# A change to a kernel

A Trainium2 kernel in raw Bass. Each change is traced through the code before it is run; then its result is given, and at the end why.

## The inputs

From the reference program:

~~~python
kernel_name = 'mk_lm_tower_d1_tok_ids1024_r4_0f86dd'
~~~

The reference program's inputs, by name, type and shape:

~~~text
x: int32 [2, 2048]
L0_tok_weight: float32 [256, 50257]
L0_tok_bias: float32 [256]
L0_attn_norm_g: float32 [256]
L0_attn_norm_b: float32 [256]
L0_attn_Wq: float32 [256, 1024]
L0_attn_Wkv: float32 [256, 2048]
L0_attn_q_scale: float32 [64]
L0_attn_k_scale: float32 [64]
L0_attn_null_kv: float32 [16, 4, 64]
L0_attn_Wout: float32 [1024, 256]
L0_ffn_gate_w: float32 [8, 256]
L0_ffn_lb_bias: float32 [8]
L0_ffn_w1: float32 [8, 256, 256]
L0_ffn_w2: float32 [8, 256, 256]
L0_ffn_cfc: float32 [256, 256]
L0_ffn_cproj: float32 [256, 256]
~~~

## The kernel

This version passes the check below. Parts that the changes do not touch are left out, as marked.

~~~python
import concourse.bass as bass
from concourse import mybir
from contextlib import ExitStack
def lm_tower_kernel(nc, x, table, tok_bias, norm_g, norm_b, Wq, Wkv, q_scale, k_scale, null_kv, Wout,
                    gate_w, lb_bias, w1, w2, cfc, cproj, out):
    fp32, fp16, bf16 = mybir.dt.float32, mybir.dt.float16, mybir.dt.bfloat16
    i32, u32 = mybir.dt.int32, mybir.dt.uint32
    ALU = mybir.AluOpType
    ACT = mybir.ActivationFunctionType
    AX = mybir.AxisListType
    NB, N = x.shape
    V, D = table.shape
    DH = q_scale.shape[0]
    H = Wq.shape[1] // DH
    NN = null_kv.shape[1] // 2
    E, HF = w1.shape[0], w1.shape[2]
    C = D // 128
    FC = HF // 128
    T = N // 128
    G = 4
    GW = G * 128
    NG = T // G
    NP = H // 2
    NK = N + NN
    TK = T + 1
    PG = T // 2 + 1
    EA = E + 1
    PAIRS = NB * NP
# ... lines 29 to 33 left out
    ROW = 64
    blocks = []
    for ig in range(NG):
        for jt in range(G * ig + G + 1):
            rows = 128 if jt < G * ig + G else NN
# ... lines 39 to 44 stand in the diff
        widths = [512] * a + ([256, 258] if it % G == G - 1 else [128 * (it % G) + 128 + NN])
        k0 = 0
        for c, w in enumerate(widths):
            units.append((it, c, k0, w, c == len(widths) - 1))
            k0 += w
    UNITS = len(units)
# ... lines 51 to 57 stand in the diff
            s = t0 + step * e
            at(s, "embed", b, e)
            at(s + 1.0, "root1", b, e)
            at(s + 2.0, "norm1", b, e)
            at(s + 3.4, "root2", b, e)
            at(s + 4.4, "norm2", b, e)
            for u in (2 * e, 2 * e + 1):
                at(s + 5.4 + 0.8 * (u % 2), "turn_x", b, u)
                at(s + 6.0 + 0.8 * (u % 2), "store_x", b, u)
    def project(t, t0):
        at(t0 - 60, "load_proj", t)
        at(t0 + 40, "load_out", t)
        for s in range(TK):
            s0 = t0 + 1 + 2.1 * s
            at(s0, "proj", t, s)
            at(s0 + 0.8, "square", t, s)
            at(s0 + 1.4, "ssq", t, s)
            at(s0 + 1.5, "inv_norm", t, s)
            at(s0 + 3.0, "unit", t, s)
            at(s0 + 3.1, "scale_k", t, s)
            if s == 0:
                at(s0 + 3.2, "null_v", t)
            if s % 2 == 1 or s == T:
                g = s // 2
                at(s0 + 4.2, "high", t, g)
                at(s0 + 4.9, "low", t, g)
                at(s0 + 5.8, "turn", t, g)
                at(s0 + 6.6, "keep", t, g)
                at(s0 + 6.7, "copy_low", t, g)
        at(t0 + 39.5, "q_rows", t, 0)
        at(t0 + 60, "q_rows", t, 1)
    def maxima(t, hd, t0, span):
        for n in range(UNITS):
            s0 = t0 + 0.2 + n * span / UNITS
            at(s0, "scores_a", t, hd, n)
            at(s0 + 0.5, "max", t, hd, n)
        at(t0 + span + 0.4, "shift", t, hd)
        at(t0 + span + 1.4, "turn_shift", t, hd)
        at(t0 + span + 1.9, "keep_shift", t, hd)
        at(t0 + span + 2.0, "put_shift", t, hd)
    def attend(t, t0):
# ... lines 99 to 109 stand in the diff
    def gate(b, t0, step):
        for e in range(T // 2):
            s = t0 + step * e
            at(s, "norm3", b, e)
            at(s + 1.0, "root3", b, e)
            at(s + 2.0, "norm_y", b, e)
            for u in (2 * e, 2 * e + 1):
                at(s + 3.0 + 0.8 * (u % 2), "turn_y", b, u)
                at(s + 3.6 + 0.8 * (u % 2), "store_y", b, u)
                at(s + 5.4 + 0.8 * (u % 2), "logits", b, u)
                at(s + 6.0 + 0.8 * (u % 2), "keep_l", b, u)
        at(t0 + step * T // 2 + 6, "sigmoid", b)
        at(t0 + step * T // 2 + 7, "route", b)
    def experts(b, t0):
        for m in range(EA * NG):
            s = t0 + 3 * m
            at(s, "first", b, m)
# ... lines 127 to 131 left out
            if m // NG == EA - 1:
                at(s + 4.2, "store", b, m % NG)
# ... lines 134 to 138 left out
    at(-146, "null_turn")
    at(-145, "null_keep")
    at(-144, "key_rows")
    for t in range(PAIRS):
        project(t, PAIR * (t - 1))
        maxima(t, 0, PAIR * t - BLKS + 1, 37)
        maxima(t, 1, PAIR * t, 38)
        attend(t, PAIR * t)
    for b in range(1, NB):
        for u in range(T):
            at(PAIR * (b * NP - 4) + BLKS + 3 + 2.4 * u, "gather", b, u)
        embed(b, PAIR * (b * NP - 2) + BLKS, 4.5)
    for b in range(NB - 1):
        gate(b, PAIR * (PAIRS - 1) + 2, 4.5)
    TAIL = PAIR * PAIRS + 14
    at(PAIR * (PAIRS - 1) + 1, "load_experts")
    gate(NB - 1, TAIL + 1, 4.5)
# ... lines 156 to 162 stand in the diff
            nth[kind] = nth.setdefault(kind, 0) + 1
            shared[(kind, which)] = (len(shared), nth[kind])
    shared_users = [(kind, count) for (kind, which), (_, count) in shared.items()]
    ctx = ExitStack()
    with ctx:
        def sb(name, shape, dt=fp32):
            return ctx.enter_context(nc.sbuf_tensor(name, shape, dt))
        def sem(name):
            return ctx.enter_context(nc.semaphore(name))
# ... lines 172 to 174 left out
        mask_a = sb("mask_a", [128, 128 + NN], bf16)
# ... lines 176 to 178 left out
        key_pos = sb("key_pos", [128, TK])
        btab = sb("btab", [128, H, TK])
        group_pos = sb("group_pos", [128, T])
        iota8 = sb("iota8", [128, E])
        bias_bc = sb("bias_bc", [128, D])
        g_col = sb("g_col", [128, C])
        b_col = sb("b_col", [128, C])
        scl = sb("scl", [128, 2, DH])
        lb_bc = sb("lb_bc", [128, E])
        gw = sb("gw", [128, C, E])
        null_k = sb("null_k", [H * NN, DH])
        null_sq = sb("null_sq", [H * NN, DH])
        null_n = sb("null_n", [H * NN, 1])
        null_blk = sb("null_blk", [H * NN, 2, DH], fp16)
        null_ka = sb("null_ka", [128, H * NN], fp16)
        idx = sb("idx", [128, NB, T], i32)
        h = sb("h", [128, NB, T, D])
        xT = sb("xT", [128, C, NK])
        xnT = sb("xnT", [128, C, N])
        xs = sb("xs", [128, 4, D])
        xn = sb("xn", [128, 4, D])
# ... lines 200 to 205 left out
        wqkv = sb("wqkv", [128, 2, C, 3 * 128])
        wo = sb("wo", [128, 2, 2, D + 1])
        sq = sb("sq", [128, 2, 256])
        ssq = sb("ssq", [128, 2, 4])
        nsq = sb("nsq", [128, 2, 4])
# ... lines 211 to 221 stand in the diff
        hid = arena[1][:, 2 * FC * GW:4 * FC * GW].rearrange("p (z f n) -> p z f n", z=2, f=FC)
        yT = [xT[:, :, 0:N], xnT[:, :, :]]
        mx = sb("mx", [128, T, SLOTS])
# ... lines 225 to 241 stand in the diff
        def bank(b):
            return ps[:, b, :]
        def bank16(b):
            return ps[:, b, :].bitcast(fp16)
        S0, O0, P0 = 2, 4, 6
# ... lines 247 to 267 left out
        wo_in = [sem(f"wo_in{i}") for i in range(2)]
        nv_in = [sem(f"nv_in{i}") for i in range(2)]
# ... lines 270 to 280 left out
        ta_done = sem("ta_done")
# ... lines 282 to 285 left out
        a_read = sem("a_read")
        max_ready = sem("max_ready")
        aug_ready = sem("aug_ready")
        aug_tr = sem("aug_tr")
        aug_kept = sem("aug_kept")
        aug_in = sem("aug_in")
        s_ready = sem("s_ready")
# ... lines 293 to 298 stand in the diff
        y_ready = sem("y_ready")
        yt_ready = sem("yt_ready")
        yt_out = sem("yt_out")
        gate_ready = sem("gate_ready")
        lg_ready = sem("lg_ready")
        ex_ready = sem("ex_ready")
        h1_ready = sem("h1_ready")
        relu_ready = sem("relu_ready")
        hid_ready = sem("hid_ready")
        h2_ready = sem("h2_ready")
# ... lines 309 to 315 stand in the diff
            if n > 0:
                eng.wait_ge(s, n)
        def batch_pair(t):
            return t // NP, t % NP
        block = ctx.enter_context(nc.Block())
        @block.sync
        def _(sp):
            with nc.allow_non_contiguous_dma(reason="token numbers"):
                sp.dma_start(idx[:, :, :], x.rearrange("b (t p) -> p b t", p=128)).then_inc(idx_in, 16)
            sp.dma_start(bias_bc[:, :], tok_bias.partition_broadcast(128)).then_inc(c_par, 16)
            with nc.allow_non_contiguous_dma(reason="small parameter columns"):
                sp.dma_start(g_col[:, :], norm_g.rearrange("(c p) -> p c", p=128)).then_inc(c_par, 16)
                sp.dma_start(b_col[:, :], norm_b.rearrange("(c p) -> p c", p=128)).then_inc(c_par, 16)
            sp.dma_start(scl[:, 0, :], q_scale.partition_broadcast(128)).then_inc(c_par, 16)
            sp.dma_start(scl[:, 1, :], k_scale.partition_broadcast(128)).then_inc(c_par, 16)
            sp.dma_start(lb_bc[:, :], lb_bias.partition_broadcast(128)).then_inc(c_par, 16)
            sp.dma_start(gw[:, :, :], gate_w.rearrange("(c p) e -> p c e", p=128)).then_inc(c_par, 16)
            nkv = null_kv.rearrange("h (n t) d -> (h n) t d", t=2)
            sp.dma_start(null_k[:, :], nkv[:, 0, :]).then_inc(c_par, 16)
            nv = null_kv.rearrange("(q a) (n t) d -> n q a t d", t=2, a=2)
            wq_v = Wq.rearrange("(c p) (n m) -> p c n m", p=128, m=128)
            wkv_v = Wkv.rearrange("(c p) (z n m) -> p c z n m", p=128, m=128, z=2)
            wo_v = Wout.rearrange("(n p) d -> n p d", p=128)
            def load_proj(t):
                p, r = t % NP, t % 2
                need(sp, proj_done, TK * (t - 1))
                sp.dma_start(wqkv[:, r, :, 0:128], wq_v[:, :, p, :]).then_inc(wqkv_in[r], 16)
                sp.dma_start(wqkv[:, r, :, 128:256], wkv_v[:, :, 0, p, :]).then_inc(wqkv_in[r], 16)
                sp.dma_start(wqkv[:, r, :, 256:384], wkv_v[:, :, 1, p, :]).then_inc(wqkv_in[r], 16)
            def load_out(t):
                p, r = t % NP, t % 2
                if t < 2:
# ... lines 348 to 358 stand in the diff
                if g == 0:
                    sp.wait_ge(nk_in, t + 1)
                if g < PG - 1:
                    col = slice(256 * g, 256 * g + 256)
                    sp.dma_start(low[r][0:DH, 0, :, col], stk[r][0:DH, 0, :, col]).then_inc(low_in, 16)
                else:
                    col = slice(N, NK)
                sp.dma_start(low[r][0:DH, 1, :, col], stk[r][DH:128, 1, :, col]).then_inc(low_in, 16)
            def put_shift(t, hd):
                k = 2 * t + hd
                sp.wait_ge(aug_kept, k + 1)
                sp.dma_start(low[t % 2][ROW:ROW + 1, 0, hd, 0:N],
                             augs[:, k % 2, :]).then_inc(aug_in, 16)
            def load_experts():
                sp.wait_ge(s_ready, PAIR * (PAIRS - 1))
                sp.wait_ge(pv_done, PAIR * (PAIRS - 1))
                sp.dma_start(w1s[:, 0:E, :, :], w1.rearrange("e (c p) f -> p e c f", p=128)).then_inc(e_par, 16)
                sp.dma_start(w2s[:, 0:E, :, :], w2.rearrange("e (c p) d -> p e c d", p=128)).then_inc(e_par, 16)
                sp.dma_start(w1s[:, E, :, :], cfc.rearrange("(c p) f -> p c f", p=128)).then_inc(e_par, 16)
                sp.dma_start(w2s[:, E, :, :], cproj.rearrange("(c p) d -> p c d", p=128)).then_inc(e_par, 16)
            def store(b, ig):
                sp.wait_ge(h2_added, 2 * (EA * NG * b + (EA - 1) * NG + ig + 1))
                sp.dma_start(out.rearrange("b (t p) d -> b p t d", p=128)[b, :, G * ig:G * ig + G, :],
                             h[:, b, G * ig:G * ig + G, :]).then_inc(stored, 16)
            for _, _, kind, which in plan:
# ... lines 384 to 397 left out
            sp.wait_ge(stored, 16 * NB * NG)
        @block.gpsimd
        def _(pool):
# ... lines 401 to 448 left out
            def null_root():
# ... lines 450 to 452 left out
                pool.tensor_tensor(null_n[:, :], null_n[:, :], minus_half[0:H * NN, 0:1], ALU.pow).then_inc(null_r_ready, 1)
            def root(k, b, e):
# ... lines 455 to 457 left out
                pool.tensor_tensor(var[:, k, b, us], mv[:, k, b, us, 1], eps[:, :], ALU.add).then_inc(var_eps[k], 1)
                pool.wait_ge(var_eps[k], n)
                pool.tensor_tensor(rstd[:, k, b, us], var[:, k, b, us], minus_half[:, 0:2], ALU.pow).then_inc(rstd_ready[k], 1)
            def inv_norm(t, s):
                n = TK * t + s
                rows, c0 = (128, 0) if s < T else (NN, 2)
                pool.wait_ge(ssq_ready, n + 1)
                pool.tensor_scalar(nsq[0:rows, s % 2, c0:4], ssq[0:rows, s % 2, c0:4], 1e-24, None, ALU.max).then_inc(nsq_ready, 1)
                pool.wait_ge(nsq_ready, n + 1)
                need(pool, qk_read, n - 1)
                pool.tensor_tensor(rnorm[0:rows, s % 2, c0:4], nsq[0:rows, s % 2, c0:4], minus_half[0:rows, c0:4], ALU.pow).then_inc(rnorm_ready, 1)
            def scale_k(t, s):
                g, rows = s // 2, 128 if s < T else NN
                k = tqk[0:rows, g % 2, 256 + 128 * (s % 2):384 + 128 * (s % 2)]
                pool.wait_ge(qk_read, TK * t + s + 1)
                pool.tensor_tensor(k, k, scl[0:rows, :, :].rearrange("p a d -> p (a d)"), ALU.mult).then_inc(scaled, 1)
            def q_rows_(t, hd):
                need(pool, s_ready, PAIR * (t - 1))
                pool.wait_ge(rnorm_ready, done["inv_norm"])
# ... lines 477 to 487 stand in the diff
                    gather_later(*which)
                elif kind == "null_root":
                    null_root()
                elif kind in ("root1", "root2", "root3"):
                    root(int(kind[4]) - 1, *which)
                elif kind == "inv_norm":
                    inv_norm(*which)
                elif kind == "scale_k":
# ... lines 496 to 502 stand in the diff
            def null_keep():
                act.wait_ge(null_turned, 1)
                nc.scalar.activation(null_ka[:, :], bank16(shared[("null_turn", ())][0] % 2)[:, 0:H * NN], ACT.Copy).then_inc(null_ready, 1)
            def store_x(b, u):
                src = bank(shared[("turn_x", (b, u))][0] % 2)
                act.wait_ge(xt_ready, T * b + u + 1)
                act.wait_ge(c_par, 16 * NPAR)
                nc.scalar.activation(xT[:, :, NN + 128 * u:NN + 128 * u + 128], src[:, 0:C * 128].rearrange("p (c n) -> p c n", c=C), ACT.Copy)
                for c in range(C):
                    last = nc.scalar.activation(xnT[:, c, 128 * u:128 * u + 128], src[:, (C + c) * 128:(C + c + 1) * 128], ACT.Identity,
                                                bias=b_col[:, c:c + 1], scale=g_col[:, c:c + 1])
                last.then_inc(xt_out, 1)
            def square(t, s):
                n = TK * t + s
                rows, c0 = (128, 0) if s < T else (NN, 128)
                act.wait_ge(proj_done, n + 1)
                need(act, ssq_ready, n - 1)
                nc.scalar.activation(sq[0:rows, s % 2, c0:256], bank(P0 + s % 2)[0:rows, c0:256], ACT.Square).then_inc(sq_ready, 1)
# ... lines 521 to 527 stand in the diff
                need(act, tr_done, PG * t + g - 1)
                if g < PG - 1:
                    nc.scalar.activation(blk[:, g % 2, :].rearrange("p (z e d) -> p z e d", z=2, d=DH)[:, :, 0:7:2, :],
                                         tqk[:, g % 2, :].rearrange("p (z e d) -> p z e d", z=2, d=DH), ACT.Copy).then_inc(hi_ready, 1)
                else:
                    nc.scalar.activation(blk[0:NN, g % 2, 512:768].rearrange("p (e z d) -> p e z d", z=2, d=DH)[:, :, 1, :],
                                         tqk[0:NN, g % 2, 256:384].rearrange("p (e d) -> p e d", d=DH), ACT.Copy).then_inc(hi_ready, 1)
            def keep(t, g):
                r = t % 2
                src = bank16(shared[("turn", (t, g))][0] % 2)
                act.wait_ge(tr_done, PG * t + g + 1)
                need(act, s_ready, PAIR * (t - 1))
                if g < PG - 1:
                    nc.scalar.activation(stk[r][:, :, :, 256 * g:256 * g + 256], src.rearrange("p (z a n) -> p z a n", z=2, a=2),
                                         ACT.Copy).then_inc(ta_done, 1)
                else:
                    nc.scalar.activation(stk[r][:, 1, :, N:NK], src[:, 512:1024].rearrange("p (a n) -> p a n", a=2)[:, :, 0:NN],
                                         ACT.Copy).then_inc(ta_done, 1)
                if g == 0:
                    p = t % NP
                    act.wait_ge(ta_done, PG * t + 1)
                    nc.scalar.activation(stk[r][:, 1, :, 0:NN], null_ka[:, 2 * NN * p:2 * NN * (p + 1)].rearrange("p (a n) -> p a n", a=2),
                                         ACT.Copy).then_inc(nk_in, 1)
            def exp(t, m):
                ig, jt, rows, c0 = blocks[m % BLKS]
                n, w = PAIR * t + m, GW - c0
# ... lines 554 to 567 stand in the diff
                                     bank(shared[("turn_y", (b, u))][0] % 2)[:, 0:C * 128].rearrange("p (c n) -> p c n", c=C),
                                     ACT.Copy).then_inc(yt_out, 1)
            def sigmoid(b):
                act.wait_ge(lg_ready, T * (b + 1))
                nc.scalar.activation(sig[:, :, :], lg[:, :, :], ACT.Exp, scale=-1.0).then_inc(ex_ready, 1)
            def relu_(b, m):
                n = EA * NG * b + m
                act.wait_ge(h1_ready, n + 1)
                need(act, hid_ready, n - 1)
                z = S0 + 2 * (n % 2)
                nc.scalar.activation(relu[:, n % 2, :, :], ps[:, z:z + FC, :], ACT.Relu).then_inc(relu_ready, 1)
            for _, _, kind, which in plan:
                if kind == "exp":
                    exp(*which)
                elif kind == "square":
                    square(*which)
                elif kind == "high":
                    high(*which)
                elif kind == "keep":
# ... lines 587 to 592 stand in the diff
                    store_y(*which)
                elif kind == "sigmoid":
                    sigmoid(*which)
                elif kind == "relu":
                    relu_(*which)
# ... lines 598 to 600 left out
        def _(dve):
            nd = [0]
            def step(ins):
                nd[0] += 1
                ins.then_inc(chain, 1)
# ... lines 606 to 616 stand in the diff
            nc.vector.memset(rl[:, :], 1.0).then_inc(c_dve, 1)
            dve.wait_ge(c_dve, 1)
            def stats_of(k, b, e, rows):
                got = [step(nc.vector.bn_stats(stats[:, (2 * k + u) % 4, :], rows[u])) for u in range(2)]
                for u in range(2):
# ... lines 622 to 624 left out
            def embed_(b, e):
# ... lines 626 to 628 left out
                link(nc.vector.tensor_tensor(h[:, b, us, :], h[:, b, us, :], bias_bc[:, :].unsqueeze(1).to_broadcast([128, 2, D]), ALU.add))
                stats_of(0, b, e, [h[:, b, 2 * e + u, :] for u in range(2)])
            def norm1(b, e):
                dve.wait_ge(rstd_ready[0], b * T // 2 + e + 1)
                need(dve, xt_ready, b * T + 2 * e - 2)
                for u in (2 * e, 2 * e + 1):
                    last = step(nc.vector.tensor_scalar(xs[:, u % 4, :], h[:, b, u, :], mv[:, 0, b, u, 0:1], rstd[:, 0, b, u:u + 1],
# ... lines 636 to 643 left out
            def null_sum():
                dve.wait_ge(null_sq_ready, 1)
                nc.vector.tensor_reduce(null_n[:, :], null_sq[:, :], AX.X, ALU.add).then_inc(null_n_ready, 1)
# ... lines 647 to 653 left out
            def key_rows():
                rows = low[0][ROW:ROW + 2, 1, 0, :]
                for i in range(2):
                    for hd in range(2):
                        if (i, hd) != (0, 0):
                            nc.vector.tensor_copy(low[i][ROW:ROW + 2, 1, hd, :], rows).then_inc(k_rows, 1)
            def ssq_(t, s):
                n = TK * t + s
                rows, c0 = (128, 0) if s < T else (NN, 2)
                dve.wait_ge(sq_ready, n + 1)
                need(dve, nsq_ready, n - 1)
                nc.vector.tensor_reduce(ssq[0:rows, s % 2, c0:4], sq[0:rows, s % 2, 64 * c0:256].rearrange("p (a d) -> p a d", d=DH),
                                        AX.X, ALU.add).then_inc(ssq_ready, 1)
            def unit(t, s):
                n, g = TK * t + s, s // 2
                rows, z0 = (128, 0) if s < T else (NN, 1)
# ... lines 670 to 677 left out
            def low_(t, g):
                dve.wait_ge(hi_ready, PG * t + g + 1)
                if g < PG - 1:
                    nc.vector.tensor_tensor(
                        blk[:, g % 2, DH:960].rearrange("p (z e d) -> p z e d", z=2, d=DH)[:, :, 0:7:2, :],
                        tqk[:, g % 2, :].rearrange("p (z e d) -> p z e d", z=2, d=DH),
                        blk[:, g % 2, :].rearrange("p (z e d) -> p z e d", z=2, d=DH)[:, :, 0:7:2, :],
                        ALU.subtract).then_inc(blk_ready, 1)
                else:
                    b2 = blk[0:NN, g % 2, 512:768].rearrange("p (e z d) -> p e z d", z=2, d=DH)
                    nc.vector.tensor_tensor(b2[:, :, 0, :], tqk[0:NN, g % 2, 256:384].rearrange("p (e d) -> p e d", d=DH),
                                            b2[:, :, 1, :], ALU.subtract).then_inc(blk_ready, 1)
            def max_(t, hd, n):
                it, c, k0, w, diag = units[n]
                k, count = shared[("scores_a", (t, hd, n))]
                dve.wait_ge(a_ready, count)
                if n == 0:
                    need(dve, max_ready, 2 * t + hd)
                nc.vector.tensor_reduce(mx[:, it, c:c + 1], bank(k % 2)[:, 0:w], AX.X, ALU.max).then_inc(a_read, 1)
            def shift(t, hd):
                k = 2 * t + hd
                dve.wait_ge(a_read, UNITS * (k + 1))
                nc.vector.tensor_reduce(rowmax[:, :], mx[:, :, :], AX.X, ALU.max).then_inc(max_ready, 1)
                dve.wait_ge(max_ready, k + 1)
                need(dve, aug_tr, k - 1)
                hh = 2 * (t % NP) + hd
                nc.vector.scalar_tensor_tensor(out=aug[:, k % 2, :], in0=group_pos[:, :], scalar=slopes[:, hh:hh + 1], in1=rowmax[:, :],
                                               op0=ALU.mult, op1=ALU.subtract).then_inc(aug_ready, 1)
            def keep_shift(t, hd):
                k = 2 * t + hd
# ... lines 708 to 713 stand in the diff
                src = bank(shared[("wout", (t, hd, ig, k))][0] % 2)
                dve.wait_ge(w_ready, n + 1)
                nc.vector.reciprocal(rl[:, n % 4:n % 4 + 1], src[:, D:D + 1]).then_inc(rl_ready, 1)
                dve.wait_ge(rl_ready, n + 1)
                need(dve, w_added, n - T + 1)
                nc.vector.scalar_tensor_tensor(out=h[:, b, it, :], in0=src[:, 0:D], scalar=rl[:, n % 4:n % 4 + 1],
                                               in1=h[:, b, it, :], op0=ALU.mult, op1=ALU.add).then_inc(w_added, 1)
            def norm3(b, e):
                need(dve, w_added, (b + 1) * NP * 2 * T)
                stats_of(2, b, e, [h[:, b, 2 * e + u, :] for u in range(2)])
            def norm_y(b, e):
                dve.wait_ge(rstd_ready[2], b * T // 2 + e + 1)
                dve.wait_ge(xt_ready, NB * T)
                need(dve, yt_ready, b * T + 2 * e - 2)
# ... lines 728 to 730 left out
            def keep_l(b, u):
                k, count = shared[("logits", (b, u))]
                dve.wait_ge(gate_ready, count)
                need(dve, ex_ready, b)
                nc.vector.tensor_copy(lg[:, u, :], bank(k % 2)[:, 0:E]).then_inc(lg_ready, 1)
            def route(b):
                dve.wait_ge(lg_ready, T * (b + 1))
                link(nc.vector.tensor_tensor(lgb[:, :, :], lg[:, :, :], lb_bc[:, :].unsqueeze(1).to_broadcast([128, T, E]), ALU.add))
                got = [step(nc.vector.max(top[:, u, :], lgb[:, u, :])) for u in range(T)]
                for u in range(T):
                    dve.wait_ge(chain, got[u])
                    last = step(nc.vector.max_index(topi[:, u, :], top[:, u, :], lgb[:, u, :]))
                dve.wait_ge(chain, last)
                link(nc.vector.tensor_copy(topf[:, :, :], topi[:, :, :]))
# ... lines 745 to 749 left out
                link(nc.vector.tensor_scalar(sig[:, :, :], sig[:, :, :], 1.0, None, ALU.add))
                link(nc.vector.reciprocal(sig[:, :, :], sig[:, :, :]))
                link(nc.vector.tensor_tensor(sig[:, :, :], sig[:, :, :], oh0[:, :, :], ALU.mult))
                link(nc.vector.tensor_reduce(wsum[:, :], sig[:, :, :], AX.X, ALU.add))
                link(nc.vector.tensor_scalar(wsum[:, :], wsum[:, :], 1e-6, None, ALU.add))
                link(nc.vector.reciprocal(wsum[:, :], wsum[:, :]))
                link(nc.vector.tensor_tensor(wmoe[:, b, :, 0:E], sig[:, :, :], wsum[:, :].unsqueeze(2).to_broadcast([128, T, E]), ALU.mult))
            def hidden(b, m):
                n = EA * NG * b + m
                dve.wait_ge(relu_ready, n + 1)
                need(dve, h2_ready, 2 * (n - 1))
                z = S0 + 2 * (n % 2)
                nc.vector.scalar_tensor_tensor(out=hid[:, n % 2, :, :], in0=ps[:, z:z + FC, :], scalar=0.0,
                                               in1=relu[:, n % 2, :, :], op0=ALU.max, op1=ALU.mult).then_inc(hid_ready, 1)
            def add_y(b, m, k):
                n = 2 * (EA * NG * b + m) + k
                e, ig = divmod(m, NG)
                dve.wait_ge(h2_ready, n + 1)
                need(dve, h2_added, n - 2 * NG + 1)
                for s in range(2):
                    u = G * ig + 2 * k + s
                    last = nc.vector.scalar_tensor_tensor(out=h[:, b, u, :], in0=bank(P0 + n % 2)[:, s * D:s * D + D],
                                                          scalar=wmoe[:, b, u, e:e + 1], in1=h[:, b, u, :], op0=ALU.mult, op1=ALU.add)
                last.then_inc(h2_added, 1)
            for _, _, kind, which in plan:
                if kind == "max":
                    max_(*which)
                elif kind == "shift":
                    shift(*which)
                elif kind == "keep_shift":
# ... lines 780 to 785 stand in the diff
                    unit(*which)
                elif kind == "low":
                    low_(*which)
                elif kind == "embed":
# ... lines 790 to 814 left out
        def _(pe):
            mm = nc.tensor.matmul
            tr = nc.tensor.transpose
            def shared_bank(kind, *which):
                k = shared[(kind, which)][0]
                if k >= 2:
                    before, count = shared_users[k - 2]
                    pe.wait_ge(RELEASE[before], count)
                return k % 2
            def null_turn():
# ... lines 825 to 827 left out
                tr(bank16(k)[:, 0:H * NN], null_blk[:, :, :].rearrange("p a d -> p (a d)"), ident16[0:H * NN, 0:H * NN]).then_inc(null_turned, 1)
            def turn_x(b, u):
# ... lines 830 to 836 left out
            def proj(t, s):
# ... lines 838 to 848 left out
                rows = 128 if s < T else NN
# ... lines 850 to 852 left out
            def turn(t, g):
# ... lines 854 to 869 left out
            def scores_a(t, hd, n):
# ... lines 871 to 881 left out
            def turn_shift(t, hd):
                pe.wait_ge(aug_ready, 2 * t + hd + 1)
                k = shared_bank("turn_shift", t, hd)
                tr(bank16(k)[0:T, 0:128], aug[:, (2 * t + hd) % 2, :], ident16[:, :]).then_inc(aug_tr, 1)
            def scores(t, m):
                hd, (ig, jt, rows, c0) = m // BLKS, blocks[m % BLKS]
                n, w = PAIR * t + m, GW - c0
                s, l = stk[t % 2], low[t % 2]
                if m % BLKS == 0:
                    pe.wait_ge(aug_in, 16 * (2 * t + hd + 1))
                    pe.wait_ge(ta_done, PG * (t + 1))
                    pe.wait_ge(nk_in, t + 1)
                need(pe, exp_done, n - 1)
                q = slice(GW * ig + c0, GW * ig + GW)
                j = slice(128 * jt, 128 * jt + rows)
                dst = bank(S0 + n % 2)
                m0 = 0 if jt > G * ig else NN
                diag = jt >= G * ig
                mm(dst[0:rows, 0:w], s[:, 1, hd, j], s[:, 0, hd, q], start=True, stop=False)
                last = mm(dst[0:rows, 0:w], l[0:ROW + 1, 1, hd, j], l[0:ROW + 1, 0, hd, q], start=False, stop=not diag)
                if diag:
                    mw = min(128 - m0, w)
                    last = mm(dst[0:rows, 0:mw], identb[0:rows, 0:rows], mask_b[0:rows, m0:m0 + mw], start=False, stop=True)
                last.then_inc(s_ready, 1)
            def values(t, m):
                hd, (ig, jt, rows, c0) = m // BLKS, blocks[m % BLKS]
                n, o = PAIR * t + m, (2 * t + m // BLKS) * NG + ig
                if m == 0:
                    pe.wait_ge(nv_in[t % 2], 16 * (t // 2 + 1))
# ... lines 911 to 923 stand in the diff
                mm(bank(z)[:, 0:D + 1], otf[:, o % 2, 128 * k:128 * k + 128], wo[:, r, hd, :], start=True, stop=True).then_inc(w_ready, 1)
            def turn_y(b, u):
                pe.wait_ge(y_ready, T * b + u + 1)
                k = shared_bank("turn_y", b, u)
                for c in range(C):
                    last = tr(bank(k)[:, c * 128:c * 128 + 128], xs[:, u % 4, c * 128:c * 128 + 128], ident[:, :])
                last.then_inc(yt_ready, 1)
            def logits(b, u):
                pe.wait_ge(yt_out, T * b + u + 1)
                k = shared_bank("logits", b, u)
                for c in range(C):
                    last = mm(bank(k)[:, 0:E], yT[b][:, c, 128 * u:128 * u + 128], gw[:, c, :], start=(c == 0), stop=(c == C - 1))
                last.then_inc(gate_ready, 1)
            def first(b, m):
                n = EA * NG * b + m
                e, ig = divmod(m, NG)
                if n == 0:
                    pe.wait_ge(e_par, 64)
                    pe.wait_ge(exp_done, PAIR * PAIRS)
                    pe.wait_ge(o_read, 2 * NG * PAIRS)
                if m == 0:
                    pe.wait_ge(yt_out, T * (b + 1))
                need(pe, hid_ready, n - 1)
                for f in range(FC):
                    for c in range(C):
                        last = mm(bank(S0 + 2 * (n % 2) + f), w1s[:, e, c, f * 128:f * 128 + 128], yT[b][:, c, ig * GW:ig * GW + GW],
                                  start=(c == 0), stop=(c == C - 1))
                last.then_inc(h1_ready, 1)
            def second(b, m, k):
                i = EA * NG * b + m
                n, (e, ig) = 2 * i + k, divmod(m, NG)
                if n == 0:
                    pe.wait_ge(qk_read, TK * PAIRS)
                    pe.wait_ge(v_read, TK * PAIRS)
                pe.wait_ge(hid_ready, i + 1)
                need(pe, h2_added, n - 1)
                for s in range(2):
                    for f in range(FC):
                        last = mm(bank(P0 + n % 2)[:, s * D:s * D + D], hid[:, i % 2, f, (2 * k + s) * 128:(2 * k + s + 1) * 128],
                                  w2s[:, e, f, :], start=(f == 0), stop=(f == FC - 1))
                last.then_inc(h2_ready, 1)
            for _, _, kind, which in plan:
                if kind == "scores":
                    scores(*which)
                elif kind == "values":
# ... lines 969 to 974 stand in the diff
                    wout(*which)
                elif kind == "proj":
                    proj(*which)
                elif kind == "turn":
                    turn(*which)
                elif kind == "turn_x":
                    turn_x(*which)
                elif kind == "turn_y":
                    turn_y(*which)
                elif kind == "logits":
                    logits(*which)
# ... lines 986 to 989 left out
                elif kind == "null_turn":
                    null_turn()
_NAMES = ["x", "table", "tok_bias", "norm_g", "norm_b", "Wq", "Wkv", "q_scale", "k_scale", "null_kv", "Wout",
          "gate_w", "lb_bias", "w1", "w2", "cfc", "cproj"]
def kernel(x, L0_tok_weight, L0_tok_bias, L0_attn_norm_g, L0_attn_norm_b, L0_attn_Wq, L0_attn_Wkv, L0_attn_q_scale,
# ... lines 995 to 1000 left out
    values = [x, np.asarray(L0_tok_weight).T, L0_tok_bias, L0_attn_norm_g, L0_attn_norm_b, L0_attn_Wq, L0_attn_Wkv,
# ... lines 1002 to 1006 left out
    for name, v in zip(_NAMES, values):
        a = np.ascontiguousarray(v)
        arrays[f"in_{name}"] = a
        args.append(nc.dram_tensor(f"in_{name}", a.shape, mb.dt.from_np(a.dtype), kind="ExternalInput").ap())
    shape = (x.shape[0], x.shape[1], L0_tok_weight.shape[0])
    args.append(nc.dram_tensor("out_0", shape, mb.dt.float32, kind="ExternalOutput").ap())
# ... lines 1013 to 1015 left out
~~~

## The check

Each version is built for the chip and then run in the instruction-level simulator with its race detector on. The run must end, and the outputs must be finite and agree with the reference within bounds. A version can fail by a data race, a semaphore race, a deadlock, NaN or inf, wrong values, a read of memory that it has not written, or a refusal by the build. The simulator fills memory that was never written with NaN and refuses most reads of bytes that still belong to an earlier tile.

## Change 1, to the kernel above

~~~diff
--- before.py
+++ after.py
@@ -39,6 +39,17 @@
             blocks.append((ig, jt, rows, max(128 * (jt - G * ig) - NN, 0)))
     BLKS = len(blocks)
     last_block = [max(m for m in range(BLKS) if blocks[m][0] == ig) for ig in range(NG)]
+    def side(ig, jt):
+        return jt % 2 if ig else 0
+    summed = {}
+    for n in range(PAIRS * 2 * BLKS):
+        on_pool = blocks[n % BLKS][0] in (0, NG - 1)
+        summed[n] = (on_pool, 1 + sum(1 for i in summed if i // (2 * BLKS) == n // (2 * BLKS) and summed[i][0] == on_pool)
+                     + sum(1 for m in range(2 * BLKS) if (blocks[m % BLKS][0] in (0, NG - 1)) == on_pool) * (n // (2 * BLKS)))
+    joins = {}
+    for o in range(PAIRS * 2 * NG):
+        joins[o] = sum(1 for i in range(o + 1) if i % NG)
+    PB = 6
     units = []
     for it in range(T):
         a = it // G
@@ -51,7 +62,7 @@
     SLOTS = NG + 1
     plan = []
     def at(time, kind, *which):
-        plan.append((time, len(plan), kind, which))
+        plan.append((round(time, 4), len(plan), kind, which))
     PAIR = 2 * BLKS
     def embed(b, t0, step):
         for e in range(T // 2):
@@ -99,11 +110,15 @@
         for m in range(PAIR):
             at(t0 + m, "scores", t, m)
             at(t0 + m + 0.5, "exp", t, m)
-            at(t0 + m + 2.4, "values", t, m)
+            at(t0 + m + 1.6, "sum_p", t, m)
+            at(t0 + (m | 1) + 2.4, "values", t, m)
         for hd in range(2):
             for ig in range(NG):
-                e0 = t0 + hd * BLKS + last_block[ig] + 3.7
-                at(e0, "keep_o", t, hd, ig)
+                e0 = t0 + hd * BLKS + last_block[ig] + 5.7
+                at(e0 - 1.5, "sums", t, hd, ig)
+                at(e0 - 1.0, "keep_o", t, hd, ig)
+                at(e0 - 0.9, "keep_sums", t, hd, ig)
+                at(e0 - 0.4, "join", t, hd, ig)
                 for k in range(G):
                     at(e0 + 0.8 + 1.6 * k, "wout", t, hd, ig, k)
                     at(e0 + 1.5 + 1.6 * k, "add_o", t, hd, ig, k)
@@ -156,7 +171,7 @@
     for b in range(NB):
         experts(b, TAIL + 3 * EA * NG * b)
     plan.sort()
-    SHARED = ("scores_a", "turn_shift", "wout", "turn", "turn_x", "turn_y", "logits", "null_turn")
+    SHARED = ("sums", "scores_a", "turn_shift", "wout", "turn", "turn_x", "turn_y", "logits", "null_turn")
     shared, nth = {}, {}
     for _, _, kind, which in plan:
         if kind in SHARED:
@@ -211,11 +226,11 @@
         rnorm = sb("rnorm", [128, 2, 4])
         tqk = sb("tqk", [128, 2, 512])
         blk = sb("blk", [128, 2, 1152], fp16)
-        STK, LOW, VT = 2 * NK, 2 * NK, TK * 3 * DH
+        STK, LOW, VT = 2 * NK, 2 * NK, TK * 2 * DH
         arena = [sb(f"arena{i}", [128, STK + LOW + VT]) for i in range(2)]
         stk = [a[:, 0:STK].bitcast(fp16).rearrange("p (z a n) -> p z a n", z=2, a=2) for a in arena]
         low = [a[:, STK:STK + LOW].bitcast(fp16).rearrange("p (z a n) -> p z a n", z=2, a=2) for a in arena]
-        vt = [a[:, STK + LOW:].rearrange("p (t z d) -> p t z d", z=3, d=DH) for a in arena]
+        vt = [a[:, STK + LOW:].rearrange("p (t z d) -> p t z d", z=2, d=DH) for a in arena]
         w1s = arena[0][:, 0:EA * C * HF].rearrange("p (e c f) -> p e c f", e=EA, c=C)
         w2s = arena[0][:, EA * C * HF:EA * (C * HF + FC * D)].rearrange("p (e c f) -> p e c f", e=EA, c=FC)
         relu = arena[1][:, 0:2 * FC * GW].rearrange("p (z f n) -> p z f n", z=2, f=FC)
@@ -225,17 +240,16 @@
         rowmax = sb("rowmax", [128, T])
         aug = sb("aug", [128, 2, T], fp16)
         augs = sb("augs", [T, 2, 128], fp16)
-        probs = sb("probs", [128, 4, GW])
+        probs = sb("probs", [128, PB, GW])
+        acc = sb("acc", [128, 2, GW])
+        ones = sb("ones", [128, DH])
+        otb = sb("otb", [DH, GW])
         otf = sb("otf", [128, 2, GW])
         rl = sb("rl", [128, 4])
-        lg = sb("lg", [128, T, E])
-        lgb = sb("lgb", [128, T, E])
-        top = sb("top", [128, T, 8])
-        topi = sb("topi", [128, T, 8], u32)
-        topf = sb("topf", [128, T, 8])
-        oh0 = sb("oh0", [128, T, E])
-        oh1 = sb("oh1", [128, T, E])
-        sig = sb("sig", [128, T, E])
+        GATE = EA * (C * HF + FC * D)
+        lg, lgb, top, topi_, topf, oh0, oh1, sig = [
+            arena[0][:, GATE + T * E * i:GATE + T * E * (i + 1)].rearrange("p (t e) -> p t e", e=E) for i in range(8)]
+        topi = topi_.bitcast(u32)
         wsum = sb("wsum", [128, T])
         wmoe = sb("wmoe", [128, NB, T, EA])
         ps = ctx.enter_context(nc.psum_tensor("ps", [128, 8, 512], fp32))
@@ -293,6 +307,11 @@
         exp_done = sem("exp_done")
         pv_done = sem("pv_done")
         o_read = sem("o_read")
+        joined = sem("joined")
+        l_ready = sem("l_ready")
+        l_read = sem("l_read")
+        sum_dve = sem("sum_dve")
+        sum_pool = sem("sum_pool")
         w_ready = sem("w_ready")
         rl_ready = sem("rl_ready")
         w_added = sem("w_added")
@@ -309,7 +328,7 @@
         h2_added = sem("h2_added")
         stored = sem("stored")
         NPAR = 8
-        RELEASE = {"scores_a": a_read, "turn_shift": aug_kept, "wout": w_added, "turn": ta_done,
+        RELEASE = {"sums": l_read, "scores_a": a_read, "turn_shift": aug_kept, "wout": w_added, "turn": ta_done,
                    "turn_x": xt_out, "turn_y": yt_out, "logits": lg_ready, "null_turn": null_ready}
         POOL_FIRST, POOL_ALL = [0], [0]
         def need(eng, s, n):
@@ -348,11 +367,11 @@
                     sp.wait_ge(c_dve, 1)
                 need(sp, w_ready, 2 * T * (t - 1))
                 sp.dma_start(wo[0:DH, r, 0, 0:D], wo_v[p, 0:DH, :]).then_inc(wo_in[r], 16)
-                sp.dma_start(wo[DH:128, r, 1, 0:D], wo_v[p, DH:128, :]).then_inc(wo_in[r], 16)
+                sp.dma_start(wo[0:DH, r, 1, 0:D], wo_v[p, DH:128, :]).then_inc(wo_in[r], 16)
             def null_v(t):
                 p, r = t % NP, t % 2
                 sp.wait_ge(v_read, TK * t + 1)
-                sp.dma_start(vt[r][0:NN, 0, 0:3:2, :], nv[:, p, :, 1, :]).then_inc(nv_in[r], 16)
+                sp.dma_start(vt[r][0:NN, 0, :, :], nv[:, p, :, 1, :]).then_inc(nv_in[r], 16)
             def copy_low(t, g):
                 r = t % 2
                 sp.wait_ge(ta_done, PG * t + g + 1)
@@ -477,11 +496,29 @@
                 pool.wait_ge(scaled, done["scale_k"])
                 for k in range(3):
                     need(pool, rstd_ready[k], done[f"root{k + 1}"])
+                need(pool, sum_pool, done["sum_p"])
                 pool.tensor_copy(low[t % 2][ROW:ROW + 2, 0, hd, 0:N],
                                  slope_rows[ROW:ROW + 2, 2 * (t % NP) + hd:2 * (t % NP) + hd + 1].to_broadcast([2, N])).then_inc(q_rows, 1)
                 pool.wait_ge(q_rows, 2 * t + hd + 1)
-            done = dict(inv_norm=0, scale_k=0, root1=0, root2=0, root3=0)
+            done = dict(inv_norm=0, scale_k=0, root1=0, root2=0, root3=0, sum_p=0)
+            def sum_p(t, m):
+                n = PAIR * t + m
+                ig, jt, rows, c0 = blocks[m % BLKS]
+                o = (2 * t + m // BLKS) * NG + ig
+                on_pool, count = summed[n]
+                if not on_pool:
+                    return
+                a = acc[0:rows, o % 2, c0:GW]
+                pool.wait_ge(exp_done, n + 1)
+                need(pool, sum_pool, count - 1)
+                if jt == 0:
+                    need(pool, l_ready, o - 1)
+                    pool.tensor_copy(a, probs[0:rows, n % PB, 0:GW - c0]).then_inc(sum_pool, 1)
+                else:
+                    pool.tensor_tensor(a, a, probs[0:rows, n % PB, 0:GW - c0], ALU.add).then_inc(sum_pool, 1)
             for _, _, kind, which in plan:
+                if kind == "sum_p":
+                    sum_p(*which)
                 if kind == "constants":
                     constants()
                 elif kind == "gather":
@@ -496,7 +533,7 @@
                     scale_k(*which)
                 elif kind == "q_rows":
                     q_rows_(*which)
-                if kind in done:
+                if kind in done and (kind != "sum_p" or summed[PAIR * which[0] + which[1]][0]):
                     done[kind] += 1
         @block.scalar
         def _(act):
@@ -521,7 +558,7 @@
                 need(act, pv_done, PAIR * (t - 1))
                 if t < 2:
                     act.wait_ge(c_dve, 1)
-                nc.scalar.activation(vt[t % 2][0:rows, s, 0:3:2, :], bank(P0 + s % 2)[0:rows, 256:384].rearrange("p (a d) -> p a d", a=2),
+                nc.scalar.activation(vt[t % 2][0:rows, s, :, :], bank(P0 + s % 2)[0:rows, 256:384].rearrange("p (a d) -> p a d", a=2),
                                      ACT.Copy).then_inc(v_read, 1)
             def high(t, g):
                 act.wait_ge(scaled, TK * t + min(2 * g + 2, TK))
@@ -554,14 +591,26 @@
                 hh = 2 * (t % NP) + m // BLKS
                 z = jt - G * ig + T - G
                 act.wait_ge(s_ready, n + 1)
-                need(act, pv_done, n - 3)
-                nc.scalar.activation(probs[0:rows, n % 4, 0:w], bank(S0 + n % 2)[0:rows, 0:w], ACT.Exp,
+                need(act, pv_done, n - PB + 1)
+                if n >= PB:
+                    on_pool, count = summed[n - PB]
+                    act.wait_ge(sum_pool if on_pool else sum_dve, count)
+                nc.scalar.activation(probs[0:rows, n % PB, 0:w], bank(S0 + n % 2)[0:rows, 0:w], ACT.Exp,
                                      bias=btab[0:rows, hh, z:z + 1]).then_inc(exp_done, 1)
             def keep_o(t, hd, ig):
                 o = (2 * t + hd) * NG + ig
                 act.wait_ge(pv_done, PAIR * t + BLKS * hd + last_block[ig] + 1)
+                if ig:
+                    need(act, joined, joins[o] - 1)
+                    nc.scalar.activation(otb[:, :], bank(O0 + o % 2)[DH:128, :], ACT.Copy).then_inc(o_read, 1)
+                else:
+                    need(act, w_ready, G * (o - 1))
+                    nc.scalar.activation(otf[0:DH, o % 2, :], bank(O0 + o % 2)[0:DH, :], ACT.Copy).then_inc(o_read, 1)
+            def keep_sums(t, hd, ig):
+                o = (2 * t + hd) * NG + ig
+                act.wait_ge(l_ready, o + 1)
                 need(act, w_ready, G * (o - 1))
-                nc.scalar.activation(otf[:, o % 2, :], bank(O0 + o % 2), ACT.Copy).then_inc(o_read, 1)
+                nc.scalar.activation(otf[DH:128, o % 2, :], bank(shared[("sums", (t, hd, ig))][0] % 2)[DH:128, :], ACT.Copy).then_inc(l_read, 1)
             def store_y(b, u):
                 act.wait_ge(yt_ready, T * b + u + 1)
                 nc.scalar.activation(yT[b][:, :, 128 * u:128 * u + 128],
@@ -587,6 +636,8 @@
                     keep(*which)
                 elif kind == "keep_o":
                     keep_o(*which)
+                elif kind == "keep_sums":
+                    keep_sums(*which)
                 elif kind == "store_x":
                     store_x(*which)
                 elif kind == "store_y":
@@ -606,11 +657,9 @@
                 return nd[0]
             def link(ins):
                 dve.wait_ge(chain, step(ins))
-            for i in range(2):
-                step(nc.vector.memset(vt[i][:, :, 1, :], 1.0))
+            step(nc.vector.memset(ones[:, :], 1.0))
             link(nc.vector.memset(wo[:, :, :, :], 0.0))
-            step(nc.vector.memset(wo[DH:128, :, 0, D:D + 1], 1.0 / DH))
-            step(nc.vector.memset(wo[0:DH, :, 1, D:D + 1], 1.0 / DH))
+            step(nc.vector.memset(wo[DH:128, :, :, D:D + 1], 1.0 / DH))
             step(nc.vector.memset(mx[:, :, :], NEG))
             step(nc.vector.memset(xT[:, :, 0:NN], 0.0))
             link(nc.vector.memset(wmoe[:, :, :, E:E + 1], 1.0))
@@ -708,6 +757,27 @@
                 dve.wait_ge(aug_tr, k + 1)
                 need(dve, aug_in, 16 * (k - 1))
                 nc.vector.tensor_copy(augs[:, k % 2, :], bank16(shared[("turn_shift", (t, hd))][0] % 2)[0:T, 0:128]).then_inc(aug_kept, 1)
+            def sum_p(t, m):
+                n = PAIR * t + m
+                ig, jt, rows, c0 = blocks[m % BLKS]
+                o = (2 * t + m // BLKS) * NG + ig
+                on_pool, count = summed[n]
+                if on_pool:
+                    return
+                a = acc[0:rows, o % 2, c0:GW]
+                dve.wait_ge(exp_done, n + 1)
+                need(dve, sum_dve, count - 1)
+                if jt == 0:
+                    need(dve, l_ready, o - 1)
+                    nc.vector.tensor_copy(a, probs[0:rows, n % PB, 0:GW - c0]).then_inc(sum_dve, 1)
+                else:
+                    nc.vector.tensor_tensor(a, a, probs[0:rows, n % PB, 0:GW - c0], ALU.add).then_inc(sum_dve, 1)
+            def join(t, hd, ig):
+                o = (2 * t + hd) * NG + ig
+                if ig:
+                    dve.wait_ge(o_read, o + 1)
+                    need(dve, w_ready, G * (o - 1))
+                    nc.vector.tensor_tensor(otf[0:DH, o % 2, :], bank(O0 + o % 2)[0:DH, :], otb[:, :], ALU.add).then_inc(joined, 1)
             def add_o(t, hd, ig, k):
                 n = ((2 * t + hd) * NG + ig) * G + k
                 it, b = G * ig + k, t // NP
@@ -780,6 +850,10 @@
                     keep_shift(*which)
                 elif kind == "add_o":
                     add_o(*which)
+                elif kind == "sum_p":
+                    sum_p(*which)
+                elif kind == "join":
+                    join(*which)
                 elif kind == "ssq":
                     ssq_(*which)
                 elif kind == "unit":
@@ -911,13 +985,23 @@
                     pe.wait_ge(v_read, TK * (t + 1))
                 if jt == 0:
                     need(pe, o_read, o - 1)
+                    need(pe, joined, joins[o - 2] if o >= 2 else 0)
                 pe.wait_ge(exp_done, n + 1)
-                mm(bank(O0 + o % 2)[:, c0:GW], vt[t % 2][0:rows, jt, hd:hd + 2, :].rearrange("p a d -> p (a d)"), probs[0:rows, n % 4, 0:GW - c0],
-                   start=(jt == 0), stop=(jt == G * ig + G)).then_inc(pv_done, 1)
+                z = side(ig, jt)
+                mm(bank(O0 + o % 2)[DH * z:DH * z + DH, c0:GW], vt[t % 2][0:rows, jt, hd, :], probs[0:rows, n % PB, 0:GW - c0],
+                   start=(jt == z), stop=(jt == G * ig + G - z)).then_inc(pv_done, 1)
+            def sums(t, hd, ig):
+                o = (2 * t + hd) * NG + ig
+                on_pool, count = summed[PAIR * t + BLKS * hd + last_block[ig]]
+                pe.wait_ge(sum_pool if on_pool else sum_dve, count)
+                z = shared_bank("sums", t, hd, ig)
+                mm(bank(z)[DH:128, :], ones[:, :], acc[:, o % 2, :], start=True, stop=True).then_inc(l_ready, 1)
             def wout(t, hd, ig, k):
                 o, r = (2 * t + hd) * NG + ig, t % 2
                 if k == 0:
                     pe.wait_ge(o_read, o + 1)
+                    pe.wait_ge(joined, joins[o])
+                    pe.wait_ge(l_read, o + 1)
                     if hd == 0 and ig == 0:
                         pe.wait_ge(wo_in[r], 32 * (t // 2 + 1))
                 z = shared_bank("wout", t, hd, ig, k)
@@ -969,6 +1053,8 @@
                     values(*which)
                 elif kind == "scores_a":
                     scores_a(*which)
+                elif kind == "sums":
+                    sums(*which)
                 elif kind == "turn_shift":
                     turn_shift(*which)
                 elif kind == "wout":
~~~

### Trace

1. Inventory, in diff order.
- `side`, `summed`, `joins`, `PB`: host tables. `plan` times are rounded.
- New kinds `sum_p`, `sums`, `keep_sums`, `join`; `values` moves to `(m | 1) + 2.4`. `sums` joins the two-bank shared ring.
- `vt` drops from 3 to 2 slots and `arena` shrinks; gate buffers become views of `arena[0]` from `GATE`.
- `probs` gets 6 slots; `acc`, `ones`, `otb` are new.
- Semaphores `joined`, `l_ready`, `l_read`, `sum_dve`, `sum_pool`.
- The second `wo` half moves to rows 0:DH; the `null_v` and V-copy destinations change.
- Pool and DVE `sum_p`; `exp` waits; `keep_o` split; `keep_sums`; the memsets; `join`; `values` by side; `sums`; `wout` waits.

2. Sizes. Widths `[256, 258]` replace 512+NN, so NN=2. A `project` of TK steps at 2.1 within 40, and `maxima` of span 37 against BLKS, fit T=16: NG=4, BLKS=5+9+13+17=44, PAIR=88, NK=2050, TK=17. DH=64. `iota8` suggests E=8; the bank layouts suggest C=2, FC=2.

3. Do the gate views fit? STK=LOW=4100, VT=17·128=2176, total 10376. GATE=9·(512+512)=9216, and eight views of 128 end at 10240, inside the arena. SBUF per partition: arenas −8704 B, gate buffers −4096 B, probs +4096, acc +4096, otb +2048, ones +256. The total shrinks by 2304 B.

4. Do the gate views hit live data? They lie in `vt[0]` (8200 to 10376), used by even pairs; `load_experts` likewise treats `arena[0]` as free after pair PAIRS-2. An early `gate(0)` first writes `lg` in `keep_l` at +8 of the last pair. The last old reader is values(PAIRS-2, 87), at +1.4. On DVE, `sum_p` of m=5 at +6.6 waits `exp_done`, and that exp waited `pv_done, n - PB + 1`, which for m=5 equals the full count of the previous pair. So a semaphore chain orders the reads before `lg`. Expert weights end at 9216, clear of the views. `sig` on ACT waits `lg_ready`. `topi_.bitcast(u32)` keeps the element size.

5. Values. Take ig=1: jt runs 0 to 8. Side 0 takes 0,2,4,6,8 with start at 0 and stop at 8; side 1 takes 1,3,5,7 with start at 1, stop at 7. Does the side-1 start cover all columns? c0 for jt=1 is max(128·(1−4)−2, 0)=0, so yes. ig=0 uses only side 0. Per the Trainium skill's PSUM page, a start clears has_written bits only in the quadrants written, so side 1's start on 64:128 leaves side 0's partial sums alone. Output at partition 64 with 64 columns is a legal column tile; both sides use row group 0 or the full rows, so no different row tiles meet in a bank.

6. Values order. m=0 and m=1 both sort at 3.4, and the append index keeps 0 first. `pv_done` counts therefore stay in block order through m=86, 87 (both 89.4).

7. The probs ring. exp(n) writes slot n%6 after `pv_done >= n-5` (values n-6 done) and after the `summed[n-6]` count. For n=6: pv_done 1, and m=0 is Pool count 1. Could exp and PE lock? values(n-6) is planned no later than n−2.6, before scores(n) at n. sum_p(n-6) is at n−4.4. No cycle.

8. Counts in `summed`. Pool takes ig 0 and 3: 5+17=22 per head, 44 per pair; DVE takes 9+13, likewise 44. m=0 gives 1; m=27 (ig 3, jt 0) gives 6; m=44 gives 23; pair 1, m=0 gives 45. Each issue order equals plan order, and `need(..., count - 1)` orders each in-place add after its predecessor, which the GPSIMD page requires across Q7 cores only but which holds here everywhere.

9. Accumulator. jt=0 copies 128 rows and c0=0, so all of `acc[:, o%2]` is written before `sums` reads it. Last block ig=0: jt=4, rows 2, c0=510, two columns from `probs[0:2, slot, 0:2]`. Reuse at o waits `l_ready >= o-1`, so sums(o-2) has read it, including when the writer changes from Pool (o=0) to DVE (o=2). For o=5 the first add is at 50.6 while sums(3) is at 47.2; no cycle.

10. `ones`: who orders its memset before `sums`? DVE's `c_dve` increment follows the linked memsets; ACT waits `c_dve` before the V copy for t<2, exp follows on ACT, then `sum_pool`, then PE. The chain exists.

11. O banks. o=1: `keep_o` reads 64:128 into `otb`, then `o_read`; `join` waits `o_read >= 2` and reads 0:64 plus `otb`, so ACT and DVE do not collide. One PSUM input only. `otb` reuse: `joins[o]-1` is the previous join; joins run 0,1,2,3,3,4. PE's next use of the bank waits `o_read >= o-1` and `joins[o-2]`; for o=3 that is 1, the join of o=1. For o=5, values are at 51.4 and join(3) at 48.3.

12. otf. All three writers wait `w_ready >= 4(o-1)`, so wout(o-2) has read the slot. `wout` waits `o_read`, `joined`, `l_read` for o; both halves are written. For ig=0 join does nothing and joins does not grow.

13. wo. Zero everywhere is linked first, then rows 64:128 column 256 become 1/64 for both heads; DMAs fill rows 0:64, columns 0:256. Output column D is 64·sum/64, the row sum, and rows 64:128 add nothing to the others. Correct.

14. V layout. `null_v` writes `[2, 2, 64]` after the V copy of s=0; slot T is read only for NN rows, which are written. Removing the ones memset leaves no unread-before-write bytes.

15. Shared ring. sums is at last+4.2, released by `keep_sums` at +4.8. Before it on ACT come exp of last+4 (its scores at +4.0 precede sums on PE) and `keep_o` at +4.7 (values at most +3.4). A later PE ring user waiting for `l_read` finds those already issued. Lags of 0.6 match those of other kinds. wout(3) ends at 54.3 before wout(4) at 54.5, and add_o 55.0 before 55.2, so counts stay ordered.

16. Pool `q_rows_` waits `done["sum_p"]`, counted only for Pool blocks, equal to what its own queue has issued. A `wait_ge(joined, 0)` at o=0 is met at once.

17. Weighing. No fault was found. The riskiest new access is `lg` over `vt[0]`, closed by `need(act, pv_done, n - PB + 1)` through DVE's `exp_done` wait. Left-out lines and the new matmul output at partition 64 keep some doubt. The forecast is a pass.

Verdict before the run: it passes the check (chance of passing: 85 in 100).

### Result

The version deadlocked.

~~~text
DeadlockException: Deadlock detected!
simulate(): machine quiescent with 23 timeline(s) still parked — deadlock:
  Core 0: DVE waits for PE, PE waits for DVE.
  Core 0: DVE is stuck at I-25132 (TensorReduce, kernel.py:745): a_ready (Sem162) is 1407 and must be >= 1408. PE I-43016 (Matmult, kernel.py:954) would add 1, but comes 1 instruction after I-43015, where PE is stuck.
  Core 0: PE is stuck at I-43015 (Matmult, kernel.py:952): w_added (Sem180) is 491 and must be >= 492. DVE I-25137 (TensorScalarPtr, kernel.py:789) would add 1, but comes 3 instructions after I-25
~~~

## Trying a fix

PE, likely in the left-out `scores_a`, lacks `w_added` 492: pair 15, head 0, ig 2, k=3. DVE waits for `a_ready` 1408 = 16·88, the last maximum of that pair; the adding instruction comes later on DVE (that line is cut). In pair time, `e0` grew by 2, so this `wout` stands at 37.3 and `add_o` at 38.0. The last `turn_y` of the early gate, also at 37.3, sorts behind it. `scores_a` at 37.3364 is then two ring places on and needs this `add_o`, yet its `max` stands at 37.8364, before `add_o`. The repair must release in ring order on DVE: `add_o` needs the 0.5 lag of `max` and `keep_shift`. This covers every such crossing, where moving one time would not. `keep_l`, with lag 0.6, has no such close follower here.

~~~diff
--- before.py
+++ after.py
@@ -122,5 +122,5 @@
                 for k in range(G):
                     at(e0 + 0.8 + 1.6 * k, "wout", t, hd, ig, k)
-                    at(e0 + 1.5 + 1.6 * k, "add_o", t, hd, ig, k)
+                    at(e0 + 1.3 + 1.6 * k, "add_o", t, hd, ig, k)
     def gate(b, t0, step):
         for e in range(T // 2):
~~~

`add_o` moves to 37.8, before `max` at 37.8364, so DVE releases the bank before it waits for the next maximum. Semaphore targets, memory and PE order stay. `add_o` now waits earlier for `wout`, but no `logits` lies within 0.1 before a `wout`, and 54.8 still precedes 55.0. The later ring users of pair 15 are sparse. The unrun gate and expert tail, and left-out lines, could still hide a fault. Chance of passing: 80 in 100.

The patched version passed the check.

The run confirms that the plan now ends and that the outputs pass; it tests neither margins nor a chip, on which the patched version was not run. The patch cures the fault and keeps all of change 1; it only moves `add_o` 0.2 ahead in DVE's plan. "This covers every such crossing" is too wide: `keep_l` still trails `logits` by 0.6 against 0.5 for `max`, so it could be mended too. "The repair must release in ring order" is too strict as well: DVE only has to issue a release before it waits for a user two or more places on in the ring, and here any `add_o` lag below 0.5364 puts it before the last `max`. Placing the PE wait in the left-out `scores_a` was marked likely.

## Why change 1 failed

Each engine issues in order, and `pe.wait_ge(RELEASE[before], count)` holds a ring user until the one two places back is released; the second rule is in the code. Before the change, +3.7 put this `wout` at 35.3 and its release at 36.0, well clear of the last maximum. A chip would hang too, since the Trainium skill's page on debugging hangs names unsatisfiable semaphore waits as a cause (not run).

The trace in hindsight. Step 15 failed: "Lags of 0.6 match those of other kinds." That holds for `turn_x`, `turn_y` and `logits`, but the printed code gives `max` 0.5 and `add_o` 1.5−0.8=0.7, both on DVE.

The step tested only the release of `sums` on ACT, against `exp` and `keep_o`, and one pair of wouts. It never merged `wout`, `turn_y` and `scores_a`, although the 2.0 move of `e0` shifted every `wout` and the last pair also runs `gate(b, PAIR * (PAIRS - 1) + 2, 4.5)`. Listing ring times near 37.3 would have shown the crossing.

Step 17 ranked `lg` over `vt[0]` as the main risk, which its own chain had closed. Step 1 noted the rounding, but no later step asked what ties it settles between `wout` and `turn_y`.

To carry over. When a change moves users of a two-slot ring in a static plan, merge all users by time and check that no engine waits for a user before it has issued its release of one two or more places back; releases in ring order are enough for this on one engine, but neighbours in the ring may swap. Unequal producer-to-release lags on one engine (here 0.5 and 0.7) allow a cycle wherever three successive users fall closer together than the difference and the first has the longer lag.
